# A change to a kernel

A Trainium2 kernel in raw Bass. Each change is traced through the code before it is run; then its result is given, and at the end why.

## The inputs

From the reference program:

~~~python
kernel_name = 'mk_xattn_seq_d2_seqx_r8_058e45'
~~~

The reference program's inputs, by name, type and shape:

~~~text
x: float32 [8, 256, 128]
ctx_1024: float32 [8, 512, 128]
mask_BxS2_bf1: bool [8, 512]
L0_xattn_swq: float32 [128, 128]
L0_xattn_sbq: float32 [128]
L0_xattn_swk: float32 [128, 128]
L0_xattn_sbk: float32 [128]
L0_xattn_swv: float32 [128, 128]
L0_xattn_sbv: float32 [128]
L0_xattn_swo: float32 [128, 128]
L0_xattn_sbo: float32 [128]
L0_xattn_cwq: float32 [128, 128]
L0_xattn_cbq: float32 [128]
L0_xattn_cwk: float32 [128, 128]
L0_xattn_cbk: float32 [128]
L0_xattn_cwv: float32 [128, 128]
L0_xattn_cbv: float32 [128]
L0_xattn_cwo: float32 [128, 128]
L0_xattn_cbo: float32 [128]
L0_xattn_w1: float32 [128, 512]
L0_xattn_b1: float32 [512]
L0_xattn_w2: float32 [512, 128]
L0_xattn_b2: float32 [128]
L0_xattn_g1: float32 [128]
L0_xattn_be1: float32 [128]
L0_xattn_g2: float32 [128]
L0_xattn_be2: float32 [128]
L0_xattn_g3: float32 [128]
L0_xattn_be3: float32 [128]
L1_xattn_Wq: float32 [128, 128]
L1_xattn_Wk: float32 [128, 128]
L1_xattn_Wv: float32 [128, 128]
L1_xattn_Wo: float32 [128, 128]
L1_xattn_g_q: float32 [128]
L1_xattn_g_c: float32 [128]
L1_xattn_g_out: float32 [128]
~~~

## The kernel

This version passes the check below. Parts that the changes do not touch are left out, as marked.

~~~python
from contextlib import ExitStack
import numpy as np
import concourse.bass as bass
from concourse import mybir
ALU = mybir.AluOpType
ACT = mybir.ActivationFunctionType
AX = mybir.AxisListType
F32 = mybir.dt.float32
BF16 = mybir.dt.bfloat16
U8 = mybir.dt.uint8
U32 = mybir.dt.uint32
B, LQ, LK, D, H, FF, WIN = 8, 256, 512, 128, 16, 512, 64
DH = D // H
P = 128
QT = LQ // P
CT_N = LK // P
BLK = WIN
NBLK = LQ // BLK
PAD = BLK
SCALE = float(DH) ** -0.5
NEG = -1.0e30
CAP = 1.0e20
TINY = 1.0e-30
LN_EPS, RMS_EPS = 1e-5, 1e-6
QUADS = H // 4
PAIRS = (3, 2, 1)
NG = sum(PAIRS)
HALF = P // 2
LOCAL = H // 2
ROW_X = DH * NG
ROW_0 = ROW_X + 3
ROW_M = HALF - 3
STACKS = 3
KEYS = (LQ, LK, LK)
TILES = (QUADS, H, H)
MAXT = (QT * QUADS, QT * H, QT * H)
UNITS = 3 * B
class Unit:
    def __init__(self, index):
        self.index = index
        self.stage, self.batch = divmod(index, B)
        self.parity, self.stack = index % 2, index % STACKS
def unit(index):
    return Unit(index) if 0 <= index < UNITS else None
ACT_SMALL = ("XC", "Q", "K", "V", "A", "T", "H")
DVE_SMALL = ("B", "M0", "M1", "D", "O", "F")
FIRST_STEP = "XC Q K"
SECOND_STEP = "XC Q B K X X V M0 X X"
SELF = "S XC B3 S raw Q M1 K X D P0 X A S P1 X M0 O S X V P2"
LAST_SELF = ("X S XC X B3 X S raw Q X M1 D X P0 X K X S A X X P1 X S X M0 X O X X V X P2 X")
CROSS_FFN = ("X S XC X S B3 X S raw Q X S K M1 X H P0a X S D X P0b F X S X S A P1a X S sq0 O X S P1b X S V sq1 X S "
             "M0 P2a X S T sq2 X S P2b X S S P3a S")
CROSS = ("X S XC X S B3 X S raw Q X S K M1 X S P0a X S D X S P0b X S A P1a X S O X S P1b X S V sq0 X S M0 P2a "
         "X S sq1 X S P2b X S T sq2 X S P3a")
LAST_STEP = "B3 raw D A O"
ALL = (0, 1, 2, 3)
SQUARES_OF = {"sq0": (0, 1), "sq1": (2, 3), "sq2": (4, 5)}
class Step:
    def __init__(self, i):
        self.i = i
        self.main, self.nxt, self.n, self.ahead = unit(i), unit(i + 1), unit(i + 2), unit(i + 3)
        self.far = unit(i + 4)
        self.before, self.old = unit(i - 1), unit(i - 2)
        self.ffn, self.ffn_old = (u if u is not None and u.stage == 1 else None for u in (unit(i - 2), unit(i - 3)))
        self.items = [item for item in self.all_items() if item[1] is not None]
    def order(self):
        if self.i < 0:
            return FIRST_STEP if self.i == -2 else SECOND_STEP
        if self.main is None:
            return LAST_STEP
        if self.main.stage == 0:
            return SELF if self.nxt.stage == 0 else LAST_SELF
        return CROSS_FFN if self.ffn_old is not None else CROSS
    def unit_of(self, name):
        if name in ("XC", "Q", "K"):
            return self.n
        if name in ("V", "M0"):
            return self.nxt
        if name == "M1":
            return self.main
        if name in ("D", "A", "O"):
            return self.before
        if name == "B":
            return unit(0)
        return self.ffn if name == "T" else self.ffn_old
# ... lines 86 to 106 left out
STEPS = [Step(i) for i in range(-2, UNITS + 1)]
# ... lines 108 to 121 left out
ACT_AT, DVE_AT = ring_places()
ACT_RING, DVE_RING = 2, 3
def values_before(u, quad=0, chunk=0):
    done = sum(4 if i < B else 8 for i in range(u.index))
    return done + (quad if u.stage == 0 else 2 * quad + chunk // 2)
def values_after(u):
    return values_before(u) + (4 if u.stage == 0 else 8)
STACK_LOADS = 16 * 4
def mask_loads(u):
    return 32 * ((u.index - u.stack) // STACKS - (2 * B + (u.stack - 2 * B) % STACKS - u.stack) // STACKS + 1)
def two_layer_kernel(nc, a, out):
    with ExitStack() as ctx:
        def sb(name, shape, dt=F32):
            return ctx.enter_context(nc.sbuf_tensor(name, shape, dt))
        def sem(name):
            return ctx.enter_context(nc.semaphore(name))
        aps = ctx.enter_context(nc.psum_tensor("aps", [P, ACT_RING, 1024], F32))
        dps = ctx.enter_context(nc.psum_tensor("dps", [P, DVE_RING, 512], F32))
        pv = ctx.enter_context(nc.psum_tensor("pv", [P, 512], F32))
        kst = [sb(f"kst{i}", [P, LOCAL, LK], BF16) for i in range(STACKS)]
        qst = [sb(f"qst{i}", [P, LOCAL, LQ], BF16) for i in range(STACKS)]
# ... lines 143 to 168 left out
            def __init__(self, name):
                self.y, self.z, self.zg = (sb(name + end, [P, QT, D]) for end in ("_y", "_z", "_zg"))
                self.bst, self.bag = sb(name + "_bst", [P, QT, 6]), sb(name + "_bag", [P, QT, 2])
                self.sq, self.ysum = sb(name + "_sq", [P, D]), sb(name + "_ysum", [P, QT])
                self.ms, self.rs = sb(name + "_ms", [P, QT]), sb(name + "_rs", [P, QT])
                self.summed, self.stats = sem(name + "_summed"), sem(name + "_stats")
                self.root, self.normed, self.scaled = sem(name + "_root"), sem(name + "_normed"), sem(name + "_scaled")
        attn_norm, ffn_norm = Norm("attn"), Norm("ffn")
        ident = sb("ident", [P, P])
        identb = sb("identb", [P, P], BF16)
        band = sb("band", [P, P], BF16)
        pick = sb("pick", [P, 72])
        win = sb("win", [P, 9, P])
# ... lines 182 to 185 left out
        w1, w2 = sb("w1", [P, FF]), sb("w2", [P, FF // P, D])
        cols = sb("cols", [P, 12])
        qk_cols = sb("qk_cols", [P, 4])
        bvb = sb("bvb", [P, 2, P])
        zero = sb("zero", [P, P])
        bo2 = [sb(f"bo2{s}", [P, D]) for s in range(2)]
        rows = sb("rows", [P, 10, D])
        bob = [rows[:, s, :] for s in range(2)]
        b2b = rows[:, 2, :]
        gam = [rows[:, 3 + i, :] for i in range(4)]
        bet = [rows[:, 7 + i, :] for i in range(3)]
        kmu = sb("kmu", [B, LK], U8)
        kmask = sb("kmask", [B, LK], BF16)
        qd = nc.dram_tensor("q_parts", [P, NG, LQ], BF16).ap()
        kd = nc.dram_tensor("k_parts", [P, NG, LK], BF16).ap()
        kmd = nc.dram_tensor("key_mask_rows", [B, LK], BF16).ap()
        qd_rows = qd.rearrange("(h d) g q -> (d g) h q", d=DH)
        kd_rows = kd.rearrange("(h d) g q -> (d g) h q", d=DH)
        x_first, first_loaded = sem("x_first"), sem("first_loaded")
        consts_loaded, x_loaded = sem("consts_loaded"), sem("x_loaded")
        stack_zeroed = [sem(f"stack_zeroed{i}") for i in range(STACKS)]
        stack_rows = [sem(f"stack_rows{i}") for i in range(STACKS)]
        mask_rows = [sem(f"mask_rows{i}") for i in range(STACKS)]
        zeros_loaded = [sem(f"zeros_loaded{i}") for i in range(STACKS)]
        mask_loaded, mask_made, mask_stored = sem("mask_loaded"), sem("mask_made"), sem("mask_stored")
        zero_set, pads_set, values_set, power_set = sem("zero_set"), sem("pads_set"), sem("values_set"), sem("power_set")
        split_set = sem("split_set")
        qk_weights, v_weights, bias_cols, bias_made = (sem("qk_weights"), sem("v_weights"), sem("bias_cols"),
                                                       sem("bias_made"))
        ctx_loaded = [sem("ctx_loaded0"), sem("ctx_loaded1")]
        squares_summed, means_made, inputs_normed = sem("squares_summed"), sem("means_made"), sem("inputs_normed")
        act_filled, act_emptied = sem("act_filled"), sem("act_emptied")
        dve_filled, dve_emptied = sem("dve_filled"), sem("dve_emptied")
        q_steps, k_steps = sem("q_steps"), sem("k_steps")
# ... lines 220 to 226 left out
        out_stored = sem("out_stored")
        waits_passed = sem("waits_passed")
        SQUARES = QT + CT_N
        def alone(eng):
            eng.sem_inc(waits_passed, 1)
        def rows_in(g, first, last):
            return slice(HALF * g + first, HALF * g + last)
        def halves(t):
            return t.rearrange("p t (g l) -> p t g l", g=2)
        def by_halves(weights):
            return weights.rearrange("p (a b e) -> p b a e", b=2, e=2 * DH)
        def as_halves(weights):
            return weights.rearrange("p (b a e) -> p b a e", b=2, a=QUADS)
        def ctx_loads(u):
            return 16 * ((u.index - B) // 2 + 1)
        def in_cross(u):
            return u.index - B
        def in_last(u):
            return u.index - 2 * B
        def load_rows(eng, i):
            for g in range(2):
                eng.dma_start(kst[i][rows_in(g, ROW_M, HALF), :, :], a["c_ones"][:, 0:LOCAL, :]
                              ).then_inc(stack_rows[i], 16)
                eng.dma_start(qst[i][rows_in(g, ROW_X, ROW_0), :, :], a["c_ones"][:, 0:LOCAL, 0:LQ]
                              ).then_inc(stack_rows[i], 16)
                slopes = a["c_slopes"].rearrange("r (a b c) k -> r a b c k", b=2, c=2)
                for c in range(2):
                    eng.dma_start(kst[i][rows_in(g, ROW_X, ROW_0), :, PAD:PAD + LQ].rearrange(
                        "r (a c) k -> r a c k", c=2)[:, :, c, :], slopes[:, :, g, c, PAD:PAD + LQ]
                        ).then_inc(stack_rows[i], 16)
                eng.dma_start(kst[i][rows_in(g, ROW_X, ROW_X + 1), :, 0:PAD],
                              a["c_mask_t"][0:1, 0:PAD].rearrange("r (o k) -> r o k", o=1
                                                                  ).to_broadcast([1, LOCAL, PAD])
                              ).then_inc(stack_rows[i], 16)
        block = ctx.enter_context(nc.Block())
        def first_loads():
            yield win[:, :, :], a["w_in"]
            yield cols[:, :], a["columns"]
            for g in range(2):
                yield (qk_cols[rows_in(g, 0, HALF), :],
                       a["columns"][:, 0:4].rearrange("(a b e) n -> a b e n", b=2, e=2 * DH)[:, g, :, :])
        def const_loads():
            yield identb[:, :], a["c_identb"]
            yield band[:, :], a["c_mask_q"][:, 1, :]
            yield wo[:, :, :], a["w_out"]
            yield pick[:, :], a["c_pick"]
            yield rows[:, :, :], a["vectors"].rearrange("(o v) d -> o v d", o=1).to_broadcast([P, 10, D])
            yield w1[:, :], a["L0_xattn_w1"]
            yield w2[:, :, :], a["L0_xattn_w2"].rearrange("(f p) d -> p f d", p=P)
        FIRST = 16 * len(list(first_loads()))
        CONSTS = 16 * len(list(const_loads()))
        STACK_ROWS = 16 * 10
        @block.sync
        def _(sp):
            sp.dma_start(xs[:, 0:2, :, :], a["x"][0:2].rearrange("b (t p) d -> p b t d", p=P)).then_inc(x_first, 16)
            sp.dma_start(ident[:, :], a["c_ident"]).then_inc(x_first, 16)
            for dst, src in first_loads():
                sp.dma_start(dst, src).then_inc(first_loaded, 16)
            for dst, src in const_loads():
                sp.dma_start(dst, src).then_inc(consts_loaded, 16)
            sp.wait_ge(stack_zeroed[1], 2)
            load_rows(sp, 1)
            def load_context(u):
                if u.index >= B + 2:
                    if u.stage == 1 or u.index - 2 < 2 * B:
                        sp.wait_ge(act_filled, ACT_AT["XC", u.index - 2] + 1)
                    else:
                        sp.wait_ge(inputs_normed, in_last(u) - 1)
                sp.dma_start(cin[u.parity][:, :, :], a["ctx_1024"][u.batch].rearrange("(t p) d -> p t d", p=P)
                             ).then_inc(ctx_loaded[u.parity], 16)
            def store_q(n):
                if n.index > 0:
                    sp.wait_ge(stacks_loaded, STACK_LOADS * n.index)
                sp.wait_ge(q_steps, 3 * n.index + 3)
                at = 0
                for count in PAIRS:
                    sp.dma_start(qd[:, at:at + count, :], qs[:, 0:count, :]).then_inc(q_stored, 16)
                    at += count
            def store_k(n):
                nk = KEYS[n.stage]
                sp.wait_ge(k_steps, 3 * n.index + 3)
                at = 0
                for part, count in enumerate(PAIRS):
                    sp.dma_start(kd[:, at:at + count, 0:nk], ks[:, part:part + 1, 0:nk].to_broadcast([P, count, nk])
                                 ).then_inc(k_stored, 16)
                    at += count
            def load_mask(n):
                if n.index >= STACKS:
                    old = unit(n.index - STACKS)
                    sp.wait_ge(act_filled, ACT_AT["S", old.index, TILES[old.stage] - 1] + 1)
                for g in range(2):
                    extra = kst[n.stack][rows_in(g, ROW_X, ROW_0), :, :]
                    if n.stage == 1 and n.batch < STACKS:
                        sp.dma_start(extra, a["c_zeros"]).then_inc(zeros_loaded[n.stack], 16)
                    elif n.stage == 2:
                        src = kmd[n.batch].rearrange("(o p k) -> o p k", o=1, p=1)
                        sp.dma_start(extra[0:1, :, :], src.to_broadcast([1, LOCAL, LK])
                                     ).then_inc(mask_rows[n.stack], 16)
            def load_stacks(n):
                nk = KEYS[n.stage]
                col = PAD if n.stage == 0 else 0
                k, q = kst[n.stack], qst[n.stack]
                if n.index < STACKS:
                    sp.wait_ge(stack_rows[n.stack], STACK_ROWS)
                sp.wait_ge(q_stored, 48 * n.index + 48)
                for g in range(2):
                    sp.dma_start(q[rows_in(g, 0, ROW_X), :, :], qd_rows[:, LOCAL * g:LOCAL * g + LOCAL, :]
                                 ).then_inc(stacks_loaded, 16)
                sp.wait_ge(k_stored, 48 * n.index + 48)
                for g in range(2):
                    sp.dma_start(k[rows_in(g, 0, ROW_X), :, col:col + nk],
                                 kd_rows[:, LOCAL * g:LOCAL * g + LOCAL, 0:nk]).then_inc(stacks_loaded, 16)
            def store_out(u):
                sp.wait_ge(attn_norm.scaled, u.index + 1)
                sp.dma_start(out[u.batch].rearrange("(t p) d -> p t d", p=P), attn_norm.zg[:, :, :]
                             ).then_inc(out_stored, 16)
            def load_maxima(u, half):
                mine = slice(LOCAL // 2 * half, LOCAL // 2 * half + LOCAL // 2)
                sp.wait_ge(dve_emptied, DVE_AT[f"M{half}", u.index] + 1)
                for g in range(2):
                    sp.dma_start(qst[u.stack][rows_in(g, ROW_M, HALF), mine, :], mT[half][12 * g:12 * g + 12, :]
                                 ).then_inc(mrows_loaded[half], 16)
            for s in STEPS:
                if s.i == -1:
                    sp.dma_start(xs[:, 2:B, :, :], a["x"][2:B].rearrange("b (t p) d -> p b t d", p=P)
                                 ).then_inc(x_loaded, 16)
                    sp.wait_ge(stack_zeroed[2], 2)
                    load_rows(sp, 2)
                    sp.dma_start(kmu[:, :], a["mask_BxS2_bf1"]).then_inc(mask_loaded, 16)
                if s.i == 2:
                    sp.wait_ge(mask_made, 1)
                    sp.dma_start(kmd, kmask[:, :]).then_inc(mask_stored, 16)
                if s.main is not None:
                    load_maxima(s.main, 1)
                if s.far is not None and s.far.stage > 0:
                    load_context(s.far)
                if s.n is not None:
                    if s.n.index == 2 * B:
                        sp.wait_ge(mask_stored, 16)
                    load_mask(s.n)
                    store_q(s.n)
                    store_k(s.n)
                early = s.main is None or s.main.stage > 0
                if s.n is not None and early:
                    load_stacks(s.n)
                if s.nxt is not None:
                    load_maxima(s.nxt, 0)
                if s.n is not None and not early:
                    load_stacks(s.n)
                if s.old is not None and s.old.stage == 2:
                    store_out(s.old)
            store_out(unit(UNITS - 1))
            sp.wait_ge(out_stored, 16 * B)
        @block.tensor
        def _(pe):
            pe.wait_ge(x_first, 32)
            def act_entry(*key):
                at = ACT_AT[key]
                if at >= ACT_RING:
                    pe.wait_ge(act_emptied, at - ACT_RING + 1)
                return aps[:, at % ACT_RING, :]
            def dve_entry(*key):
                at = DVE_AT[key]
                if at >= DVE_RING:
                    pe.wait_ge(dve_emptied, at - DVE_RING + 1)
                return dps[:, at % DVE_RING, :]
            def one_hot(g):
                return identb[rows_in(g, 0, HALF), HALF * g:HALF * g + BLK]
            def scores(u, t):
# ... lines 396 to 414 left out
                else:
                    quad, chunks, j = t // 4, t % 4 // 2, t % 2
                    for c in range(2):
                        for g in range(2):
                            at, key = 512 * g + c * LQ, (2 * chunks + c) * P
                            mm = nc.tensor.matmul(dst[:, at:at + LQ],
                                                  k[rows_in(g, 0, HALF), 2 * quad + j, key:key + P],
                                                  q[rows_in(g, 0, HALF), 2 * quad + j, :], start=True, stop=True)
                mm.then_inc(act_filled, 1)
            def max_scores(u, n):
                if n == 0:
                    pe.wait_ge(stacks_loaded, STACK_LOADS * (u.index + 1))
                    if u.stage == 2:
                        pe.wait_ge(mask_rows[u.stack], mask_loads(u))
                    if u.index < STACKS:
                        pe.wait_ge(stack_rows[u.stack], STACK_ROWS)
                    if u.stage == 1 and u.batch < STACKS:
                        pe.wait_ge(zeros_loaded[u.stack], 32)
                tile, four = n // 2 % QT, n // 4
                k, q = kst[u.stack], qst[u.stack]
                if u.stage == 0:
                    both = [dve_entry("X", u.index, n + g) for g in range(2)]
                    for half in range(2):
                        for g in range(2):
                            nc.tensor.matmul(both[g][BLK * half:BLK * half + BLK, :].rearrange("p (h k) -> p h k", h=4),
                                             one_hot(g),
                                             band[rows_in(g, 0, HALF), :].rearrange("p (o k) -> p o k", o=1
                                                                                    ).to_broadcast([BLK, 4, P]),
                                             start=True, stop=False, skip_group_check=True)
                    for j in range(4):
# ... lines 445 to 456 left out
                        mm = nc.tensor.matmul(dve_entry("X", u.index, n + g),
                                              q[rows_in(g, 0, ROW_M), four, tile * P:(tile + 1) * P],
                                              k[rows_in(g, 0, ROW_M), four, :], start=True, stop=True)
# ... lines 460 to 478 left out
            def act_small(name, u):
# ... lines 480 to 482 left out
                if name == "XC":
# ... lines 484 to 489 left out
                        pe.wait_ge(x_loaded, 16)
                    for t in range(QT):
                        src = xn[:, t, :] if s == 2 else xs[:, u.batch, t, :]
                        mm = nc.tensor.transpose(dst[:, t * P:(t + 1) * P], src, ident[:, :])
                    if s > 0:
                        for t in range(CT_N):
                            src = cn[:, t, :] if s == 2 else cin[u.parity][:, t, :]
                            mm = nc.tensor.transpose(dst[:, LQ + t * P:LQ + (t + 1) * P], src, ident[:, :])
                elif name == "Q":
                    if u.index == 0:
                        pe.wait_ge(first_loaded, FIRST)
                        pe.wait_ge(qk_weights, 6)
                    pe.wait_ge(act_emptied, ACT_AT["XC", u.index] + 1)
                    mm = nc.tensor.matmul(dst[:, 0:LQ], w[f"q{s}"], x[:, PAD:], start=True, stop=True)
                elif name == "K":
                    pe.wait_ge(act_emptied, ACT_AT["XC", u.index] + 1)
                    mm = nc.tensor.matmul(dst[:, 0:KEYS[s]], w[f"k{s}"], x[:, PAD:] if s == 0 else ct,
                                          start=True, stop=True)
                elif name == "V":
                    if u.index == 0:
                        pe.wait_ge(pads_set, 2)
                        pe.wait_ge(v_weights, 1)
                    pe.wait_ge(act_emptied, ACT_AT["XC", u.index] + 1)
                    for c in range(4):
                        src = x[:, c * BLK:c * BLK + P] if s == 0 else ct[:, c * P:(c + 1) * P]
                        mm = nc.tensor.matmul(dst[:, c * P:(c + 1) * P], src, w[f"v{s}"], start=True, stop=True)
                elif name == "A":
                    pe.wait_ge(dve_emptied, DVE_AT["D", u.index] + 1)
                    for t in range(QT):
                        mm = nc.tensor.transpose(dst[:, t * P:(t + 1) * P], att[:, t, :], ident[:, :])
                elif name == "T":
                    pe.wait_ge(x2_steps, 2 * in_cross(u) + 1)
                    for t in range(QT):
                        mm = nc.tensor.transpose(dst[:, t * P:(t + 1) * P], x2[:, t, :], ident[:, :])
                elif name == "H":
                    pe.wait_ge(act_emptied, ACT_AT["T", u.index] + 1)
                    for f in range(FF // P):
                        mm = nc.tensor.matmul(dst[:, f * LQ:(f + 1) * LQ], w1[:, f * P:(f + 1) * P], x2T[:, :],
                                              start=True, stop=True)
                mm.then_inc(act_filled, 1)
            def dve_small(name, u):
                dst = dve_entry(name, u.index)
                s = u.stage
                if name == "B":
                    pe.wait_ge(consts_loaded, CONSTS)
                    pe.wait_ge(bias_cols, 2)
                    for k in range(2):
                        mm = nc.tensor.matmul(dst[:, k * D:(k + 1) * D], bvb[:, k, :], wo[:, k, :],
                                              start=True, stop=True)
                elif name == "D":
                    pe.wait_ge(raw_copied, u.index + 1)
                    for t in range(QT):
                        for r in range(2):
                            at = (2 * t + r) * 72
                            mm = nc.tensor.matmul(dst[:, at:at + 72], raw[:, r * LQ + t * P:r * LQ + (t + 1) * P],
                                                  pick[:, :], start=True, stop=True)
                elif name == "O":
                    pe.wait_ge(act_emptied, ACT_AT["A", u.index] + 1)
                    for t in range(QT):
                        mm = nc.tensor.matmul(dst[:, t * D:(t + 1) * D], attT[:, t * P:(t + 1) * P], wo[:, s, :],
                                              start=True, stop=True)
                elif name in ("M0", "M1"):
                    half = int(name[1])
                    pe.wait_ge(m_steps[half], 5 * u.index + 5)
                    for t in range(QT):
                        mm = nc.tensor.transpose(dst.bitcast(BF16)[:, t * P:(t + 1) * P], msplit[half][:, t, :],
                                                 identb[:, :])
                elif name == "F":
                    pe.wait_ge(act_emptied, ACT_AT["H", u.index] + 1)
                    for t in range(QT):
                        for f in range(FF // P):
                            mm = nc.tensor.matmul(dst[:, t * D:(t + 1) * D], hT[:, f, t * P:(t + 1) * P],
                                                  w2[:, f, :], start=(f == 0), stop=(f == FF // P - 1))
                mm.then_inc(dve_filled, 1)
            for s in STEPS:
                for kind, u, what in s.items:
# ... lines 566 to 568 left out
                        max_scores(u, 2 * what)
                    elif kind == "values":
                        weighted_values(u, *what)
                    elif kind == "act":
                        act_small(what, u)
                    elif kind == "dve":
                        dve_small(what, u)
        @block.scalar
        def _(act):
            act.wait_ge(power_set, 1)
            nc.scalar.copy(spare[:, :], minushalf[:, :])
            act.wait_ge(stack_zeroed[0], 2)
            load_rows(act, 0)
            act.wait_ge(first_loaded, FIRST)
            def entry(*key):
                act.wait_ge(act_filled, ACT_AT[key] + 1)
                return aps[:, ACT_AT[key] % ACT_RING, :]
            def exponentials(u, t):
                src = entry("S", u.index, t)
                quad, part = (t, 0) if u.stage == 0 else (t // 4, t % 4)
                if part % 2 == 0 and u.index > 0:
                    old = unit(u.index - 1)
                    act.wait_ge(pv_done, values_before(old, quad, 0 if old.stage == 0 else 2 if u.stage == 0 else part) + 1)
                nc.scalar.activation(probs[:, quad, part * 1024:(part + 1) * 1024], src, ACT.Exp, scale=SCALE
                                     ).then_inc(act_emptied, 1)
            def take(name, u):
                s = u.stage
                src = entry(name, u.index)
                if name == "XC":
                    n = LQ if s == 0 else LQ + LK
                    nc.scalar.copy(xc[u.parity][:, PAD:PAD + n], src[:, 0:n]).then_inc(act_emptied, 1)
                elif name in ("Q", "K"):
                    n = LQ if name == "Q" else KEYS[s]
                    dst, parts, steps, stored = (qf, qs, q_steps, q_stored) if name == "Q" else (kf, ks, k_steps, k_stored)
                    if u.index > 0:
                        act.wait_ge(steps, 3 * u.index)
                        act.wait_ge(stored, 48 * u.index)
                    for to in (dst[:, 0:n], parts[:, 0, 0:n]):
                        if s == 2:
                            ins = nc.scalar.copy(to, src[:, 0:n])
                        else:
                            col = 2 * s + (name == "K")
                            ins = nc.scalar.activation(to, src[:, 0:n], ACT.Identity, bias=qk_cols[:, col:col + 1])
                    ins.then_inc(act_emptied, 1)
                elif name == "V":
                    if u.index < 2:
                        act.wait_ge(values_set, 2)
                    else:
                        act.wait_ge(pv_done, values_after(unit(u.index - 2)))
                    for gg in range(2):
                        first = 4 * gg
# ... lines 620 to 625 left out
                elif name == "A":
                    if u.index > 0:
                        act.wait_ge(dve_filled, DVE_AT["O", u.index - 1] + 1)
                    nc.scalar.copy(attT[:, :], src[:, 0:LQ]).then_inc(act_emptied, 1)
                elif name == "T":
                    nc.scalar.copy(x2T[:, :], src[:, 0:LQ]).then_inc(act_emptied, 1)
                elif name == "H":
                    if u.batch > 0:
                        act.wait_ge(dve_filled, DVE_AT["F", u.index - 1] + 1)
                    for f in range(FF // P):
                        ins = nc.scalar.activation(hT[:, f, :], src[:, f * LQ:(f + 1) * LQ], ACT.Gelu,
                                                   bias=cols[:, 6 + f:7 + f])
                    ins.then_inc(act_emptied, 1)
            def copy_raw(u):
                act.wait_ge(pv_done, values_after(u))
                if u.index > 0:
                    act.wait_ge(dve_filled, DVE_AT["D", u.index - 1] + 1)
                nc.scalar.copy(raw[:, :], pv[:, :]).then_inc(raw_copied, 1)
            def square_inputs(u, which):
                if which[0] == 0:
                    act.wait_ge(x_ready, u.index - B + 1)
                    act.wait_ge(ctx_loaded[u.parity], ctx_loads(u))
                    if u.batch > 0:
                        act.wait_ge(means_made, 2 * in_last(u))
                for k in which:
                    src = xs[:, u.batch, k, :] if k < QT else cin[u.parity][:, k - QT, :]
                    if in_last(u) * SQUARES + k > 0:
                        act.wait_ge(squares_summed, in_last(u) * SQUARES + k)
                    nc.scalar.activation(nsq[:, :], src, ACT.Square, accum_out=nsum[:, k:k + 1]
                                         ).then_inc(squares_summed, 1)
            for s in STEPS:
                for kind, u, what in s.items:
                    if kind == "scores":
                        exponentials(u, what)
                    elif kind == "act":
                        take(what, u)
                    elif kind == "raw":
                        copy_raw(u)
                    elif kind == "squares":
                        square_inputs(u, what)
        @block.vector
        def _(dve):
            nc.vector.memset(minushalf[:, :], -0.5).then_inc(power_set, 1)
            nc.vector.memset(zero[:, :], 0.0).then_inc(zero_set, 1)
            nc.vector.memset(kst[2][:, :, :].bitcast(U32), 0).then_inc(stack_zeroed[2], 1)
            nc.vector.memset(qst[2][:, :, :].bitcast(U32), 0).then_inc(stack_zeroed[2], 1)
            dve.wait_ge(first_loaded, FIRST)
            for s in range(3):
                for i, n in enumerate("qk"):
                    dst, src = as_halves(w[n + str(s)]), by_halves(win[:, 3 * s + i, :])
                    if s == 2:
                        ins = nc.vector.tensor_scalar(dst, src, cols[:, 4 + i:5 + i], None, ALU.mult)
                    else:
                        ins = nc.vector.tensor_copy(dst, src)
                    ins.then_inc(qk_weights, 1)
            nc.vector.tensor_scalar(w["v2"], win[:, 8, :], cols[:, 5:6], None, ALU.mult).then_inc(v_weights, 1)
            for i in range(2):
                nc.vector.memset(xc[i][:, 0:PAD], 0.0).then_inc(pads_set, 1)
            dve.wait_ge(zero_set, 1)
            for s in range(2):
                nc.vector.tensor_scalar(bvb[:, s, :], zero[:, :], cols[:, 10 + s:11 + s], None, ALU.add
                                        ).then_inc(bias_cols, 1)
            for i in range(2):
                nc.vector.memset(vp[i][:, :, :, :], 0.0).then_inc(zero_set, 1)
            for i in range(2):
                dve.wait_ge(zero_set, 2 + i)
                for gg in range(2):
                    for r in range(2):
# ... lines 694 to 696 left out
            def make_key_mask():
                dve.wait_ge(mask_loaded, 16)
                nc.vector.tensor_scalar(kmask[:, :], kmu[:, :], -NEG, NEG, ALU.mult, ALU.add).then_inc(mask_made, 1)
            def entry(*key):
                dve.wait_ge(dve_filled, DVE_AT[key] + 1)
                return dps[:, DVE_AT[key] % DVE_RING, :]
            def maximum(u, n):
                src = entry("X", u.index, n)
                half = n // (MAXT[u.stage] // 2)
                if n % (MAXT[u.stage] // 2) == 0 and u.index > 0:
                    dve.wait_ge(m_steps[half], 5 * u.index)
                g, tile = n % 2, n // 2 % QT
                if u.stage == 0:
                    at = 8 * half + 4 * g
                    ins = nc.vector.tensor_reduce(negmax[:, tile, at:at + 4], src.rearrange("p (h k) -> p h k", h=4),
                                                  AX.X, ALU.max, negate=True)
                else:
                    at = 8 * half + 4 * g + n // 4 % 4
                    ins = nc.vector.tensor_reduce(negmax[:, tile, at:at + 1], src, AX.X, ALU.max, negate=True)
                ins.then_inc(dve_emptied, 1)
            def take(name, u):
                s = u.stage
                src = entry(name, u.index)
                if name == "B":
                    dve.wait_ge(consts_loaded, CONSTS)
                    nc.vector.tensor_tensor(bo2[0][:, :], src[:, 0:D], bob[0], ALU.add).then_inc(bias_made, 1)
                    nc.vector.tensor_tensor(bo2[1][:, :], src[:, D:2 * D], bob[1], ALU.add).then_inc(dve_emptied, 1)
                elif name == "D":
                    both = src[:, 0:4 * 72].rearrange("p (g c) -> p g c", g=4)
                    nc.vector.tensor_scalar(den[:, :, :], both[:, :, 64:72], TINY, None, ALU.max).then_inc(den_steps, 1)
                    dve.wait_ge(den_steps, 2 * u.index + 1)
                    nc.vector.reciprocal(rden[:, :, :], den[:, :, :]).then_inc(den_steps, 1)
                    dve.wait_ge(den_steps, 2 * u.index + 2)
                    if u.index > 0:
                        dve.wait_ge(act_filled, ACT_AT["A", u.index - 1] + 1)
                    nc.vector.tensor_tensor(
                        att[:, :, :].rearrange("p t (r h d) -> p (t r) h d", r=2, d=DH),
                        both[:, :, 0:64].rearrange("p g (h d) -> p g h d", d=DH),
                        rden[:, :, :].rearrange("p g (h o) -> p g h o", o=1).to_broadcast([P, 4, 8, DH]),
                        ALU.mult).then_inc(dve_emptied, 1)
                elif name in ("M0", "M1"):
                    half = int(name[1])
                    if u.index > 0:
                        dve.wait_ge(mrows_loaded[half], 32 * u.index)
                    nc.vector.tensor_copy(mT[half][:, :], src.bitcast(BF16)[0:3 * H // 2, 0:LQ]).then_inc(dve_emptied, 1)
                elif name in ("O", "F"):
                    chain, other = (attn_norm, xb) if name == "O" else (ffn_norm, x2b[u.parity])
                    count = u.index if name == "O" else in_cross(u)
                    if name == "O":
                        dve.wait_ge(xb_ready, u.index + 1)
                    else:
                        dve.wait_ge(x2_steps, 2 * in_cross(u) + 2)
                    if count > 0:
                        dve.wait_ge(chain.scaled, count)
                        alone(dve)
                    nc.vector.tensor_tensor(chain.y[:, :, :].rearrange("p t d -> p (t d)"), src[:, 0:QT * D],
                                            other[:, :, :].rearrange("p t d -> p (t d)"), ALU.add
                                            ).then_inc(dve_emptied, 1)
                    dve.wait_ge(dve_emptied, DVE_AT[name, u.index] + 1)
                    for t in range(QT):
                        if s == 2:
# ... lines 758 to 760 left out
                            if t < QT - 1:
                                dve.wait_ge(chain.stats, QT * count + t + 1)
                        else:
                            nc.vector.bn_stats(chain.bst[:, t, :], chain.y[:, t, :]).then_inc(chain.summed, 1)
                    if s < 2:
                        for t in range(QT):
                            dve.wait_ge(chain.summed, QT * count + t + 1)
                            alone(dve)
                            nc.vector.bn_aggr(chain.bag[:, t, :], chain.bst[:, t, :]).then_inc(chain.stats, 1)
# ... lines 770 to 779 left out
        def _(pool):
            for i in range(2):
                nc.gpsimd.memset(kst[i][:, :, :].bitcast(U32), 0).then_inc(stack_zeroed[i], 1)
                nc.gpsimd.memset(qst[i][:, :, :].bitcast(U32), 0).then_inc(stack_zeroed[i], 1)
            for i in range(2):
                nc.gpsimd.memset(msplit[i][:, :, :], 0.0).then_inc(split_set, 1)
            pool.wait_ge(split_set, 2)
            pool.wait_ge(power_set, 1)
            def rows_of(t):
                return t.rearrange("p (o d) -> p o d", o=1).to_broadcast([P, QT, D])
# ... lines 790 to 806 left out
            def norm_inputs(u):
# ... lines 808 to 814 left out
                pool.wait_ge(means_made, 2 * in_last(u) + 2)
                pool.wait_ge(act_filled, ACT_AT["XC", u.index - 1] + 1)
                alone(pool)
                r = nrs[:, :].rearrange("p (t o) -> p t o", o=1).to_broadcast([P, SQUARES, D])
# ... lines 819 to 821 left out
            def split(u, src, rest, parts, n, name, steps):
                pool.wait_ge(act_emptied, ACT_AT[name, u.index] + 1)
                nc.gpsimd.tensor_tensor(rest[:, 0:n], src[:, 0:n], parts[:, 0, 0:n], ALU.subtract).then_inc(steps, 1)
                nc.gpsimd.tensor_tensor(parts[:, 1, 0:n], src[:, 0:n], parts[:, 0, 0:n], ALU.subtract
                                        ).then_inc(steps, 1)
                pool.wait_ge(steps, 3 * u.index + 2)
                nc.gpsimd.tensor_tensor(parts[:, 2, 0:n], rest[:, 0:n], parts[:, 1, 0:n], ALU.subtract
                                        ).then_inc(steps, 1)
# ... lines 830 to 858 left out
            def layer_norm(chain, u, count, g, dst, ready):
                root(chain, u, count)
                for t in range(QT):
                    nc.gpsimd.tensor_scalar(chain.z[:, t, :], chain.y[:, t, :], chain.bag[:, t, 0:1],
                                            chain.rs[:, t:t + 1], ALU.subtract, ALU.mult).then_inc(chain.normed, 1)
                pool.wait_ge(chain.normed, QT * count + QT)
                nc.gpsimd.tensor_tensor(chain.zg[:, :, :], chain.z[:, :, :], rows_of(gam[g]), ALU.mult
                                        ).then_inc(chain.scaled, 1)
                pool.wait_ge(chain.scaled, count + 1)
                nc.gpsimd.tensor_tensor(dst[:, :, :], chain.zg[:, :, :], rows_of(bet[g]), ALU.add
                                        ).then_inc(ready, 1)
            def finish_attention(u):
                chain = attn_norm
                if u.stage == 2:
                    if u.batch > 0:
                        pool.wait_ge(out_stored, 16 * u.batch)
                    root(chain, u, u.index)
                    for t in range(QT):
# ... lines 877 to 918 left out
    band = (j <= i + BLK) & (j > i)
# ... lines 920 to 941 left out
def kernel(**inputs):
# ... lines 943 to 947 left out
    def take(*names):
        return [np.asarray(given.pop(n)) for n in names]
# ... lines 950 to 961 left out
    for name, value in given.items():
        value = np.ascontiguousarray(value)
        arrays[f"in_{name}_dram"] = value
        args[name] = nc.dram_tensor(f"in_{name}_dram", value.shape, _mybir.dt.from_np(value.dtype),
                                    kind="ExternalInput").ap()
    out = nc.dram_tensor("out_0_dram", (B, LQ, D), F32, kind="ExternalOutput").ap()
# ... lines 968 to 971 left out
~~~

## The check

Each version is built for the chip and then run in the instruction-level simulator with its race detector on. The run must end, and the outputs must be finite and agree with the reference within bounds. A version can fail by a data race, a semaphore race, a deadlock, NaN or inf, wrong values, a read of memory that it has not written, or a refusal by the build. The simulator fills memory that was never written with NaN and refuses most reads of bytes that still belong to an earlier tile. The race detector takes semaphore waits and drains, with what follows from them, as order. Queue order serves between TensorE's matmuls and transposes, except in the row-tile case below; on another engine it does not order a compute instruction's write after an earlier compute instruction's read, whatever the distance. It also counts as data races, when nothing orders them, two engines on one PSUM bank and 32-partition quadrant, reads included; two matmuls from different row tiles of one tiling mode into one bank and quadrant; and two Pool instructions in which different Q7 cores both read or both write the same 16 partitions, the cores being counted from each operand's start partition. A wait on an engine's compute instruction covers its earlier compute instructions. Most reads of SBUF or PSUM bytes last written under another tensor's name are refused, padding included.

## Change 1, to the kernel above

~~~diff
--- before.py
+++ after.py
@@ -45,7 +45,7 @@
 ACT_SMALL = ("XC", "Q", "K", "V", "A", "T", "H")
 DVE_SMALL = ("B", "M0", "M1", "D", "O", "F")
 FIRST_STEP = "XC Q K"
-SECOND_STEP = "XC Q B K X X V M0 X X"
+SECOND_STEP = "XC Q K X X V M0 X X B"
 SELF = "S XC B3 S raw Q M1 K X D P0 X A S P1 X M0 O S X V P2"
 LAST_SELF = ("X S XC X B3 X S raw Q X M1 D X P0 X K X S A X X P1 X S X M0 X O X X V X P2 X")
 CROSS_FFN = ("X S XC X S B3 X S raw Q X S K M1 X H P0a X S D X P0b F X S X S A P1a X S sq0 O X S P1b X S V sq1 X S "
@@ -201,7 +201,8 @@
         kmd = nc.dram_tensor("key_mask_rows", [B, LK], BF16).ap()
         qd_rows = qd.rearrange("(h d) g q -> (d g) h q", d=DH)
         kd_rows = kd.rearrange("(h d) g q -> (d g) h q", d=DH)
-        x_first, first_loaded = sem("x_first"), sem("first_loaded")
+        x_first, win_loaded, first_loaded = sem("x_first"), sem("win_loaded"), sem("first_loaded")
+        masks_loaded = sem("masks_loaded")
         consts_loaded, x_loaded = sem("consts_loaded"), sem("x_loaded")
         stack_zeroed = [sem(f"stack_zeroed{i}") for i in range(STACKS)]
         stack_rows = [sem(f"stack_rows{i}") for i in range(STACKS)]
@@ -243,49 +244,48 @@
             return u.index - B
         def in_last(u):
             return u.index - 2 * B
-        def load_rows(eng, i):
+        def load_rows(eng):
             for g in range(2):
-                eng.dma_start(kst[i][rows_in(g, ROW_M, HALF), :, :], a["c_ones"][:, 0:LOCAL, :]
-                              ).then_inc(stack_rows[i], 16)
-                eng.dma_start(qst[i][rows_in(g, ROW_X, ROW_0), :, :], a["c_ones"][:, 0:LOCAL, 0:LQ]
-                              ).then_inc(stack_rows[i], 16)
+                eng.dma_start(kst[0][rows_in(g, ROW_M, HALF), :, :], a["c_ones"][:, 0:LOCAL, :]
+                              ).then_inc(stack_rows[0], 16)
+                eng.dma_start(qst[0][rows_in(g, ROW_X, ROW_0), :, :], a["c_ones"][:, 0:LOCAL, 0:LQ]
+                              ).then_inc(stack_rows[0], 16)
                 slopes = a["c_slopes"].rearrange("r (a b c) k -> r a b c k", b=2, c=2)
                 for c in range(2):
-                    eng.dma_start(kst[i][rows_in(g, ROW_X, ROW_0), :, PAD:PAD + LQ].rearrange(
+                    eng.dma_start(kst[0][rows_in(g, ROW_X, ROW_0), :, PAD:PAD + LQ].rearrange(
                         "r (a c) k -> r a c k", c=2)[:, :, c, :], slopes[:, :, g, c, PAD:PAD + LQ]
-                        ).then_inc(stack_rows[i], 16)
-                eng.dma_start(kst[i][rows_in(g, ROW_X, ROW_X + 1), :, 0:PAD],
+                        ).then_inc(stack_rows[0], 16)
+                eng.dma_start(kst[0][rows_in(g, ROW_X, ROW_X + 1), :, 0:PAD],
                               a["c_mask_t"][0:1, 0:PAD].rearrange("r (o k) -> r o k", o=1
                                                                   ).to_broadcast([1, LOCAL, PAD])
+                              ).then_inc(stack_rows[0], 16)
+        def copy_rows(eng, i):
+            for g in range(2):
+                eng.dma_start(kst[i][rows_in(g, ROW_X, HALF), :, :], kst[0][rows_in(g, ROW_X, HALF), :, :]
+                              ).then_inc(stack_rows[i], 16)
+                eng.dma_start(qst[i][rows_in(g, ROW_X, ROW_0), :, :], qst[0][rows_in(g, ROW_X, ROW_0), :, :]
                               ).then_inc(stack_rows[i], 16)
         block = ctx.enter_context(nc.Block())
-        def first_loads():
-            yield win[:, :, :], a["w_in"]
-            yield cols[:, :], a["columns"]
-            for g in range(2):
-                yield (qk_cols[rows_in(g, 0, HALF), :],
-                       a["columns"][:, 0:4].rearrange("(a b e) n -> a b e n", b=2, e=2 * DH)[:, g, :, :])
         def const_loads():
-            yield identb[:, :], a["c_identb"]
-            yield band[:, :], a["c_mask_q"][:, 1, :]
             yield wo[:, :, :], a["w_out"]
+            yield rows[:, :, :], a["vectors"].rearrange("(o v) d -> o v d", o=1).to_broadcast([P, 10, D])
             yield pick[:, :], a["c_pick"]
-            yield rows[:, :, :], a["vectors"].rearrange("(o v) d -> o v d", o=1).to_broadcast([P, 10, D])
-            yield w1[:, :], a["L0_xattn_w1"]
-            yield w2[:, :, :], a["L0_xattn_w2"].rearrange("(f p) d -> p f d", p=P)
-        FIRST = 16 * len(list(first_loads()))
-        CONSTS = 16 * len(list(const_loads()))
-        STACK_ROWS = 16 * 10
+        FIRST = 16 * 3
+        EARLY = 16 * len(list(const_loads()))
+        CONSTS = EARLY + 32
+        STACK_ROWS = (16 * 10, 16 * 4, 16 * 4)
         @block.sync
         def _(sp):
             sp.dma_start(xs[:, 0:2, :, :], a["x"][0:2].rearrange("b (t p) d -> p b t d", p=P)).then_inc(x_first, 16)
             sp.dma_start(ident[:, :], a["c_ident"]).then_inc(x_first, 16)
-            for dst, src in first_loads():
-                sp.dma_start(dst, src).then_inc(first_loaded, 16)
-            for dst, src in const_loads():
-                sp.dma_start(dst, src).then_inc(consts_loaded, 16)
-            sp.wait_ge(stack_zeroed[1], 2)
-            load_rows(sp, 1)
+            sp.dma_start(win[:, :, :], a["w_in"]).then_inc(win_loaded, 16)
+            for g in range(2):
+                sp.dma_start(qk_cols[rows_in(g, 0, HALF), :],
+                             a["columns"][:, 0:4].rearrange("(a b e) n -> a b e n", b=2, e=2 * DH)[:, g, :, :]
+                             ).then_inc(first_loaded, 16)
+            sp.dma_start(cols[:, :], a["columns"]).then_inc(first_loaded, 16)
+            sp.wait_ge(stack_zeroed[0], 2)
+            load_rows(sp)
             def load_context(u):
                 if u.index >= B + 2:
                     if u.stage == 1 or u.index - 2 < 2 * B:
@@ -327,7 +327,7 @@
                 col = PAD if n.stage == 0 else 0
                 k, q = kst[n.stack], qst[n.stack]
                 if n.index < STACKS:
-                    sp.wait_ge(stack_rows[n.stack], STACK_ROWS)
+                    sp.wait_ge(stack_rows[n.stack], STACK_ROWS[n.stack])
                 sp.wait_ge(q_stored, 48 * n.index + 48)
                 for g in range(2):
                     sp.dma_start(q[rows_in(g, 0, ROW_X), :, :], qd_rows[:, LOCAL * g:LOCAL * g + LOCAL, :]
@@ -348,10 +348,15 @@
                                  ).then_inc(mrows_loaded[half], 16)
             for s in STEPS:
                 if s.i == -1:
+                    for i in range(1, STACKS):
+                        sp.wait_ge(stack_zeroed[i], 2)
+                        copy_rows(sp, i)
                     sp.dma_start(xs[:, 2:B, :, :], a["x"][2:B].rearrange("b (t p) d -> p b t d", p=P)
                                  ).then_inc(x_loaded, 16)
-                    sp.wait_ge(stack_zeroed[2], 2)
-                    load_rows(sp, 2)
+                if s.i == 0:
+                    sp.dma_start(w1[:, :], a["L0_xattn_w1"]).then_inc(consts_loaded, 16)
+                    sp.dma_start(w2[:, :, :], a["L0_xattn_w2"].rearrange("(f p) d -> p f d", p=P)
+                                 ).then_inc(consts_loaded, 16)
                     sp.dma_start(kmu[:, :], a["mask_BxS2_bf1"]).then_inc(mask_loaded, 16)
                 if s.i == 2:
                     sp.wait_ge(mask_made, 1)
@@ -366,7 +371,7 @@
                     load_mask(s.n)
                     store_q(s.n)
                     store_k(s.n)
-                early = s.main is None or s.main.stage > 0
+                early = s.i == -2 or s.i >= B
                 if s.n is not None and early:
                     load_stacks(s.n)
                 if s.nxt is not None:
@@ -427,7 +432,9 @@
                     if u.stage == 2:
                         pe.wait_ge(mask_rows[u.stack], mask_loads(u))
                     if u.index < STACKS:
-                        pe.wait_ge(stack_rows[u.stack], STACK_ROWS)
+                        pe.wait_ge(stack_rows[u.stack], STACK_ROWS[u.stack])
+                    if u.index == 0:
+                        pe.wait_ge(masks_loaded, 32)
                     if u.stage == 1 and u.batch < STACKS:
                         pe.wait_ge(zeros_loaded[u.stack], 32)
                 tile, four = n // 2 % QT, n // 4
@@ -496,18 +503,21 @@
                             src = cn[:, t, :] if s == 2 else cin[u.parity][:, t, :]
                             mm = nc.tensor.transpose(dst[:, LQ + t * P:LQ + (t + 1) * P], src, ident[:, :])
                 elif name == "Q":
-                    if u.index == 0:
-                        pe.wait_ge(first_loaded, FIRST)
-                        pe.wait_ge(qk_weights, 6)
                     pe.wait_ge(act_emptied, ACT_AT["XC", u.index] + 1)
+                    if u.batch == 0:
+                        pe.wait_ge(qk_weights, 2 * s + 1)
                     mm = nc.tensor.matmul(dst[:, 0:LQ], w[f"q{s}"], x[:, PAD:], start=True, stop=True)
                 elif name == "K":
                     pe.wait_ge(act_emptied, ACT_AT["XC", u.index] + 1)
+                    if u.batch == 0:
+                        pe.wait_ge(qk_weights, 2 * s + 2)
                     mm = nc.tensor.matmul(dst[:, 0:KEYS[s]], w[f"k{s}"], x[:, PAD:] if s == 0 else ct,
                                           start=True, stop=True)
                 elif name == "V":
                     if u.index == 0:
+                        pe.wait_ge(win_loaded, 16)
                         pe.wait_ge(pads_set, 2)
+                    if u.batch == 0 and s == 2:
                         pe.wait_ge(v_weights, 1)
                     pe.wait_ge(act_emptied, ACT_AT["XC", u.index] + 1)
                     for c in range(4):
@@ -523,6 +533,8 @@
                         mm = nc.tensor.transpose(dst[:, t * P:(t + 1) * P], x2[:, t, :], ident[:, :])
                 elif name == "H":
                     pe.wait_ge(act_emptied, ACT_AT["T", u.index] + 1)
+                    if u.batch == 0:
+                        pe.wait_ge(consts_loaded, CONSTS)
                     for f in range(FF // P):
                         mm = nc.tensor.matmul(dst[:, f * LQ:(f + 1) * LQ], w1[:, f * P:(f + 1) * P], x2T[:, :],
                                               start=True, stop=True)
@@ -531,7 +543,7 @@
                 dst = dve_entry(name, u.index)
                 s = u.stage
                 if name == "B":
-                    pe.wait_ge(consts_loaded, CONSTS)
+                    pe.wait_ge(consts_loaded, EARLY)
                     pe.wait_ge(bias_cols, 2)
                     for k in range(2):
                         mm = nc.tensor.matmul(dst[:, k * D:(k + 1) * D], bvb[:, k, :], wo[:, k, :],
@@ -575,11 +587,12 @@
                         dve_small(what, u)
         @block.scalar
         def _(act):
+            act.dma_start(identb[:, :], a["c_identb"]).then_inc(masks_loaded, 16)
+            act.dma_start(band[:, :], a["c_mask_q"][:, 1, :]).then_inc(masks_loaded, 16)
             act.wait_ge(power_set, 1)
             nc.scalar.copy(spare[:, :], minushalf[:, :])
-            act.wait_ge(stack_zeroed[0], 2)
-            load_rows(act, 0)
-            act.wait_ge(first_loaded, FIRST)
+            for dst, src in const_loads():
+                act.dma_start(dst, src).then_inc(consts_loaded, 16)
             def entry(*key):
                 act.wait_ge(act_filled, ACT_AT[key] + 1)
                 return aps[:, ACT_AT[key] % ACT_RING, :]
@@ -600,6 +613,8 @@
                 elif name in ("Q", "K"):
                     n = LQ if name == "Q" else KEYS[s]
                     dst, parts, steps, stored = (qf, qs, q_steps, q_stored) if name == "Q" else (kf, ks, k_steps, k_stored)
+                    if u.index == 0:
+                        act.wait_ge(first_loaded, FIRST)
                     if u.index > 0:
                         act.wait_ge(steps, 3 * u.index)
                         act.wait_ge(stored, 48 * u.index)
@@ -669,8 +684,10 @@
             nc.vector.memset(zero[:, :], 0.0).then_inc(zero_set, 1)
             nc.vector.memset(kst[2][:, :, :].bitcast(U32), 0).then_inc(stack_zeroed[2], 1)
             nc.vector.memset(qst[2][:, :, :].bitcast(U32), 0).then_inc(stack_zeroed[2], 1)
-            dve.wait_ge(first_loaded, FIRST)
+            dve.wait_ge(win_loaded, 16)
             for s in range(3):
+                if s == 2:
+                    dve.wait_ge(first_loaded, FIRST)
                 for i, n in enumerate("qk"):
                     dst, src = as_halves(w[n + str(s)]), by_halves(win[:, 3 * s + i, :])
                     if s == 2:
@@ -718,7 +735,7 @@
                 s = u.stage
                 src = entry(name, u.index)
                 if name == "B":
-                    dve.wait_ge(consts_loaded, CONSTS)
+                    dve.wait_ge(consts_loaded, EARLY)
                     nc.vector.tensor_tensor(bo2[0][:, :], src[:, 0:D], bob[0], ALU.add).then_inc(bias_made, 1)
                     nc.vector.tensor_tensor(bo2[1][:, :], src[:, D:2 * D], bob[1], ALU.add).then_inc(dve_emptied, 1)
                 elif name == "D":
~~~

### Trace

1. Hunks in order.
- SECOND_STEP: B moves from between Q and K to the end. Touches the dps ring places.
- Semaphores: adds win_loaded and masks_loaded.
- load_rows now fills stack 0 only. New copy_rows fills kst[i] and qst[i] from stack 0. STACK_ROWS becomes (160, 64, 64).
- const_loads shrinks to wo, rows, pick. EARLY = 48, CONSTS = 80, FIRST = 48.
- SP start: win on win_loaded; qk_cols twice and cols on first_loaded; then load_rows.
- SP step -1: copy_rows for 1 and 2. SP step 0: w1 and w2 on consts_loaded, kmu on mask_loaded.
- `early` becomes `s.i == -2 or s.i >= B`.
- PE: max_scores of unit 0 waits masks_loaded 32; Q and K wait on qk_weights by stage; V waits win_loaded, and v_weights at stage 2; H waits CONSTS; B waits EARLY.
- ACT: issues identb and band, then the three const_loads; waits FIRST at its first Q/K.
- DVE: waits win_loaded, then FIRST at s == 2; B waits EARLY.

2. Constants. DH = 8, NG = 6, ROW_X = 48, ROW_0 = 51, ROW_M = 61. load_rows issues, per g, ones for k, ones for q, two slopes, one pad: 5 × 2 = 10, so 160. copy_rows issues 2 per g, so 64. FIRST: two qk_cols and one cols, 48. All agree.

3. Does copy_rows read stack 0 before load_rows has landed? Two DMAs on one queue are not ordered by it, as the Trainium skill's DMA page states; a completion wait is needed. At i = -2, n is unit 0 and early is true, so load_stacks(0) runs `sp.wait_ge(stack_rows[n.stack], STACK_ROWS[n.stack])` with 160. That is before the i = -1 copies. Rows 51..60 of kst[0] come from the memset, covered by `sp.wait_ge(stack_zeroed[0], 2)`. Writes into stacks 1 and 2 follow their own stack_zeroed waits. Covered.

4. Can a later writer hit stack 0 while the copy reads it? load_stacks(0) writes rows 0..47; the copy reads 48..63. load_maxima writes qst rows 61..63; the copy takes qst rows 48..50. The first writer of kst[0] rows 48..50 is load_mask for unit 9, after SP has waited stack_rows[1] and stack_rows[2] at 64 in load_stacks(1) and (2). No overlap.

5. Contents of the copy: kst[0] rows 48..63 hold the pad mask, the slopes, zeros and ones, in the same columns that each stack received before. Values are equal.

6. identb and band: the first PE readers are unit 0's X matmuls, after `pe.wait_ge(masks_loaded, 32)` at n == 0, as far as printed. M0's transposes come later on PE. Both DMAs must land for 32.

7. Weights. PE Q of unit 0 waits qk_weights 1, K waits 2; Q and K of unit 8 wait 3 and 4, of unit 16 wait 5 and 6. DVE increments them in the order q0, k0, q1, k1, q2, k2. The s == 2 scaling reads cols after FIRST. bvb reads cols after that same wait. ACT reads qk_cols after `act.wait_ge(first_loaded, FIRST)` at u.index 0, which also covers the Gelu bias from cols. Where w["v0"] and w["v1"] live is left out; the win_loaded wait at V fits win slices, and the point is left there.

8. w1 and w2: read by H and F; H of unit 8 waits 80, the total of all five loads. F follows H on PE. Complete totals cannot be met early.

9. consts_loaded at value 48. Incrementers: ACT issues wo, rows, pick (48 in all); SP issues w1 and w2 (32 more) at s.i == 0. Waiters at 48: PE in B and DVE in B. Can w1 or w2 increments arrive before these waits have passed? What must SP pass before it issues w1?
- i = -1: stack_zeroed waits, copies, the x load.
- store_q(1): stacks_loaded 64, q_steps 6. store_k(1): k_steps 6.
- early is false at -1, so load_maxima(unit 0, 0) runs: `dve_emptied, DVE_AT["M0", 0] + 1`.
- load_stacks(1): stack_rows[1] 64, q_stored 96, k_stored 96.
- i = 0: w1 is issued at once, ahead of load_maxima(main, 1).

10. Which of those lies behind B? The new PE order at step -1 is XC, Q, K, X, X, V, M0, X, X, B. Q and K of unit 1 and M0 of unit 0 all precede B. With two dps entries per X item, M0 takes place 4, the next X items take 5..8, and B takes place 9. SP's M0 wait is for dve_emptied 5, four entries short of the last X and five short of B. PE's wait for B comes after all of this, and DVE's wait later still.

11. Does something order ACT's three loads before SP's w1? ACT never waits on consts_loaded. The printed PE, DVE and SP waits before M0 do not name it. DMAs issued by ACT finish independently of ACT's later instructions, so ACT's XC/Q/K work proves nothing about wo, rows or pick. Pool's split_maxima and residual are partly left out; a Pool wait on B's bias there would have to come before M0's m_steps to order it, and the printed lines show none.

12. Consequence. A state is reachable with w1 and w2 having added up to 32 and ACT's loads only 16 or more, for a sum of 48. `pe.wait_ge(consts_loaded, EARLY)` then passes with wo possibly unlanded. The Trainium skill's DMA page warns of this arithmetic: DMAs in flight sharing one semaphore let a wait pass on the other's increments. Under the old order B preceded K, and one full total was awaited, so the question did not arise. The wait can be met by different increments; it also leaves reads of wo and rows unordered with their writes, through the same hole.

13. Remaining places. Deadlock from `early` at -1: M0 of unit 0 needs X items of unit 0 and Pool's split, not load_stacks(1), so the changed order ends. V of unit 0 needs no SP action of that step. kmu moved to step 0: SP waits mask_made at i = 2, after issuing kmu; the place of make_key_mask on DVE is left out. B's dps place is computed by ring_places for both engines. Pick is read by D after B on PE.

14. Weighing. Copies, totals and weight waits hold. The fault is the EARLY threshold on a semaphore that SP also raises with nothing behind B ordering it. The run's values would probably be right in time, but the detector judges order. The forecast is a semaphore race on consts_loaded, with a data race on wo or rows as the nearest alternative.

Verdict before the run: it fails with a semaphore race (chance of passing: 22 in 100).

### Result

The version failed with a semaphore race.

~~~text
SemaphoreRace: SP (I-114) increments semaphore 114:consts_loaded from 48 to 64 and is not ordered after PE (I-805)'s wait for it >= 48, which can be met by Activation (I-7260) (incremented it to 16), Activation (I-7261) (incremented it to 32), Activation (I-7262) (incremented it to 48) and also by Activation (I-7261) (incremented it to 32), Activation (I-7262) (incremented it to 48) and this update: on hardware the wait may pass after either.
~~~

## Trying a fix

Steps 9 to 12 found this: PE (I-805) is B's wait for EARLY = 48, SP (I-114) is an FFN weight load at step 0, and Activation's I-7260 to I-7262 are the three const loads. The FFN loads need their own semaphore, waited for at 32 before H.

~~~diff
--- before.py
+++ after.py
@@ -203,5 +203,5 @@
         kd_rows = kd.rearrange("(h d) g q -> (d g) h q", d=DH)
         x_first, win_loaded, first_loaded = sem("x_first"), sem("win_loaded"), sem("first_loaded")
-        masks_loaded = sem("masks_loaded")
+        masks_loaded, ffn_weights = sem("masks_loaded"), sem("ffn_weights")
         consts_loaded, x_loaded = sem("consts_loaded"), sem("x_loaded")
         stack_zeroed = [sem(f"stack_zeroed{i}") for i in range(STACKS)]
@@ -273,5 +273,6 @@
         FIRST = 16 * 3
         EARLY = 16 * len(list(const_loads()))
-        CONSTS = EARLY + 32
+        CONSTS = EARLY
+        FFN_LOADS = 16 * 2
         STACK_ROWS = (16 * 10, 16 * 4, 16 * 4)
         @block.sync
@@ -355,7 +356,7 @@
                                  ).then_inc(x_loaded, 16)
                 if s.i == 0:
-                    sp.dma_start(w1[:, :], a["L0_xattn_w1"]).then_inc(consts_loaded, 16)
+                    sp.dma_start(w1[:, :], a["L0_xattn_w1"]).then_inc(ffn_weights, 16)
                     sp.dma_start(w2[:, :, :], a["L0_xattn_w2"].rearrange("(f p) d -> p f d", p=P)
-                                 ).then_inc(consts_loaded, 16)
+                                 ).then_inc(ffn_weights, 16)
                     sp.dma_start(kmu[:, :], a["mask_BxS2_bf1"]).then_inc(mask_loaded, 16)
                 if s.i == 2:
@@ -535,5 +536,5 @@
                     pe.wait_ge(act_emptied, ACT_AT["T", u.index] + 1)
                     if u.batch == 0:
-                        pe.wait_ge(consts_loaded, CONSTS)
+                        pe.wait_ge(ffn_weights, FFN_LOADS)
                     for f in range(FF // P):
                         mm = nc.tensor.matmul(dst[:, f * LQ:(f + 1) * LQ], w1[:, f * P:(f + 1) * P], x2T[:, :],
~~~

After the patch only wo, rows and pick raise consts_loaded, so 48 is its full total for both PE and DVE in B. H waits for 32, the full total of w1 and w2, and F follows H on PE. CONSTS stays defined at 48, so a left-out wait that uses it can still be met. One more semaphore is needed. The remaining risk is a second fault in left-out lines, such as the key mask's place or Pool's reads of rows; the printed orders look sound. Chance of passing: 85 in 100.

The patched version passed the check.

The run confirms that a separate `ffn_weights` semaphore removes the race and that no second fault shows; the patched version was not run on a chip. The patch cures the fault and gives up one semaphore, no part of the change. Keeping `CONSTS` defined serves only a guessed wait in left-out lines, which the run does not test alone. Another place: SP could wait for `consts_loaded` at `EARLY` before w1.

## Why change 1 failed

Among equal DMA increments, as here, a wait for at least a count is safe against an increment that it did not count only if that increment is ordered after the wait, or after the increments that the wait counted. SP's FFN loads were ordered after neither. The Trainium skill's DMA page has the same arithmetic for DMAs in flight on one semaphore.

The earlier kernel put seven loads on `consts_loaded`, and every printed wait took the full `CONSTS`. A chip could be harmed: reads could precede the landing of wo or `rows`.

The trace in hindsight. Steps 9, 10 and 12 decide the case, and they hold. The result settles the doubt of step 11: no unseen Pool or other wait orders SP's w1 after PE's wait. The second fault named, wo or `rows` read unordered with its write, comes through the same hole, and the patched version passed without it. The place of w["v0"] and w["v1"] in step 7, and that of `make_key_mask` in step 13, rested on left-out lines. The patched version keeps both as they were, and it passed. The end of the run without deadlock in step 13 leaned partly on unseen `split_maxima` lines; the patched version bears it out.

To carry over. When a change splits one batch of DMA loads between two issuing engines and adds a wait for a partial total, check whether the later loads on that semaphore are ordered after every partial wait, or after the loads that the wait counts. Moving the waiting instruction later in its engine's order can remove the first protection.
